# A change to a kernel

A Trainium2 kernel in raw Bass. Each change is traced through the code before it is run; then its result is given, and at the end why.

## The inputs

The reference program's inputs, by name, type and shape:

~~~text
x: float32 [8, 256, 256]
cond_1024: float32 [8, 256]
ctx_1024: float32 [8, 256, 256]
L0_xcond_q_mu: float32 [1, 1, 256]
L0_xcond_q_logsig: float32 [1, 1, 256]
L0_xcond_lnkv_g: float32 [256]
L0_xcond_lnkv_b: float32 [256]
L0_xcond_lnq_g: float32 [256]
L0_xcond_lnq_b: float32 [256]
L0_xcond_lnm_g: float32 [256]
L0_xcond_lnm_b: float32 [256]
L0_xcond_lnp_g: float32 [256]
L0_xcond_lnp_b: float32 [256]
L0_xcond_wk: float32 [256, 256]
L0_xcond_bk: float32 [256]
L0_xcond_wv: float32 [256, 256]
L0_xcond_bv: float32 [256]
L0_xcond_wq: float32 [256, 256]
L0_xcond_bq: float32 [256]
L0_xcond_wu: float32 [256, 256]
L0_xcond_bu: float32 [256]
L0_xcond_w1: float32 [256, 256]
L0_xcond_b1: float32 [256]
L0_xcond_w2: float32 [256, 256]
L0_xcond_b2: float32 [256]
L0_ffn_W_fc: float32 [1024, 256]
L0_ffn_ln_w: float32 [1024]
L0_ffn_ln_b: float32 [1024]
L0_ffn_W_proj: float32 [256, 1024]
~~~

## The kernel

This version passes the check below. Parts that the changes do not touch are left out, as marked.

~~~python
from contextlib import ExitStack
import concourse.bass as bass
from concourse import mybir
F32 = mybir.dt.float32
F16 = mybir.dt.float16
ALU = mybir.AluOpType
ACT = mybir.ActivationFunctionType
AX = mybir.AxisListType
B, N, K, D, H = 8, 256, 256, 256, 1024
ROUNDS = 3
P = 128
C2 = D // P
J2 = N // P
HT = H // P
HALF = 512
LOGIT_SCALE = float(D) ** 0.5
EPS_ATTN = 1e-8
LN_EPS = 1e-5
EPS_TERNARY = 1e-6
STEPS = 2 * B
LEAD = 7
WARM_UP = 11
SUM_STEP = 5
CHUNK = 2 * H * D // P // (ROUNDS - 1) // B
RING = 2
LOW, APPLY = (3, 2), (5, 3)
Q_STATS, Q_APPLY = 3, 2
STAT_SLOTS = 4 * 2 + 3 * B
COL = {name: C2 * i for i, name in enumerate(
    ["lnkv_g", "lnkv_b", "lnq_g", "lnm_g", "lnm_b", "bk", "bv", "b1"])}
COL_LNB = C2 * len(COL)
NCOL = COL_LNB + HT
ROW = {name: D * i for i, name in enumerate(["bu", "q_mu", "q_logsig", "lnp_g", "lnp_b", "b2"])}
ROWS_EARLY = 3 * D
ROW_LNW = D * len(ROW)
ROW_COND = ROW_LNW + H
NROW = ROW_COND + B * D
def build(nc, x, ctx_in, w_nat, w_tr, w_fc_t, w_proj_t, cols, rows, out):
    with ExitStack() as stack:
        def sb(name, shape, dt=F32):
            return stack.enter_context(nc.sbuf_tensor(name, [P] + shape, dt))
        def sem(name):
            return stack.enter_context(nc.semaphore(name))
        ps_t = [stack.enter_context(nc.psum_tensor(f"ps_t{i}", [P, HALF], F32)) for i in range(2)]
        ps_mid = [stack.enter_context(nc.psum_tensor(f"ps_mid{i}", [P, HALF], F32)) for i in range(2)]
        ps_low = [stack.enter_context(nc.psum_tensor(f"ps_low{i}", [P, 2, HALF], F32)) for i in range(2)]
        X = sb("X", [B, J2, D])
        S = sb("S", [B, J2, D])
        Y = sb("Y", [B, J2, D])
        XH = sb("XH", [B, J2, D])
        KT = sb("KT", [B, C2, N])
        V = sb("V", [B, J2, D + 2])
        XT = sb("XT", [2, C2, K])
        PR = sb("PR", [4, J2, K])
        GT = sb("GT", [4, C2, K])
        wn = sb("wn", [5, C2, D])
        wt = sb("wt", [3, C2, D])
        Wkq = sb("Wkq", [C2, D])
        Wvu = sb("Wvu", [C2, D])
        wf = sb("wf", [2 * H * D // P])
        w3 = sb("w3", [2 * H * D // P], F16)
        below = sb("below", [2, CHUNK])
        colv = sb("colv", [NCOL])
        rowv = sb("rowv", [NROW])
        vbias = sb("vbias", [J2, D])
        lnb_out = sb("lnb_out", [J2, D])
        ident = sb("ident", [P])
        ones = sb("ones", [P])
        bcol = sb("bcol", [C2, P])
        lnbh = sb("lnbh", [HT], F16)
        lnbl = sb("lnbl", [HT], F16)
        lnb_row = sb("lnb_row", [D])
        ckv = sb("ckv", [4, 1])
        kgain = sb("kgain", [C2])
        kbias = sb("kbias", [C2])
        b1fold = sb("b1fold", [C2])
        absum = sb("absum", [2])
        thr = sb("thr", [2, 2])
        nmax = sb("nmax", [B, J2])
        rsum = sb("rsum", [B, J2])
        rinv = sb("rinv", [B, J2])
        cinv = sb("cinv", [B, J2, 1])
        mhalf = sb("mhalf", [J2])
        cond_row = rowv[:, ROW_COND:].rearrange("p (b d) -> p b d", b=B)
        def row(name):
            return rowv[:, ROW[name]:ROW[name] + D]
        def col(name, c):
            return colv[:, COL[name] + c:COL[name] + c + 1]
        WK, WV, WU, W1, W2 = range(5)
        TK, TQ, TV = range(3)
        W1g = wt[:, TK]
        WfT = w3[:, 0:C2 * H].rearrange("p (c h) -> p c h", c=C2)
        WpT = w3[:, C2 * H:].rearrange("p (t d) -> p t d", t=HT)
        Gf = KT[:, :, :, :].rearrange("p b c n -> p (b c n)")[:, 0:2 * H].rearrange("p (r h) -> p r h", r=2)
        GC = KT[:, :, :, :].rearrange("p b c n -> p (b c n)")[:, 2 * H:4 * H].rearrange("p (r h) -> p r h", r=2)
        XR = PR[:, 0:2]
        vf = V[:, :, :, :].rearrange("p b j d -> p (b j d)")
        def halves(at, n):
            return vf[:, at:at + n // 2].bitcast(F16)
# ... lines 100 to 104 left out
        XTl = halves(C2 * N, 2 * C2 * N).rearrange("p (u c k) -> p u c k", u=2, c=C2)
        GTh = halves(2 * C2 * N, 2 * HT * P).rearrange("p (r t k) -> p r t k", r=2, t=HT)
        GTl = halves(2 * C2 * N + HT * P, 2 * HT * P).rearrange("p (r t k) -> p r t k", r=2, t=HT)
        ctx_in_sem = [sem(f"ctx_in{u}") for u in range(2)]
        x_in_sem = [sem(f"x_in{u}") for u in range(2)]
        cols_in = sem("cols_in")
        bu_in = sem("bu_in")
        rows_in = sem("rows_in")
        wkq_in = sem("wkq_in")
        wk_in = sem("wk_in")
        wvu_in = sem("wvu_in")
        mlp_in = sem("mlp_in")
        ffn_in = sem("ffn_in")
        stored = sem("stored")
        consts = sem("consts")
        stats_set = sem("stats_set")
        c_ready = sem("c_ready")
        w_prod = sem("w_prod")
        w_fold = sem("w_fold")
        cv_spread = sem("cv_spread")
        sig_ready = sem("sig_ready")
        xc_ready = sem("xc_ready")
        xq_ready = sem("xq_ready")
        xm_ready = sem("xm_ready")
        xf_ready = sem("xf_ready")
        x_scaled = sem("x_scaled")
        x_unit = sem("x_unit")
        y_half = sem("y_half")
        p_gained = sem("p_gained")
# ... lines 134 to 187 left out
        lnc, lnx = Norm("lnc", 2, xc_ready, 1), Norm("lnx", 2, x_unit, 1)
# ... lines 189 to 193 left out
        def flat(t, b):
            return t[:, b].rearrange("p j d -> p (j d)")
        def early(n):
            return isinstance(n, int) and n < 2
        def pairs(eng, step, start=0, lo=1, hi=B // 2 - 1):
            for b in range(start, 2 * lo):
                step(b, b % 2, b, None)
            with eng.Fori(lo, hi) as i:
                for u in range(2):
                    step(2 * i + u, u, None, None)
            for b in range(2 * hi, B):
                step(b, b % 2, None, b)
        def in_rounds(step):
            for s in range(LEAD):
                step(0, s, False)
            for t in range(ROUNDS - 1):
                for s in range(LEAD, STEPS + LEAD):
                    step(t, s, False)
            for s in range(LEAD, STEPS + LEAD):
                step(ROUNDS - 1, s, True)
        def item(t, s, lag, last):
            i = s - lag
            if i < 0 or (last and i >= STEPS):
                return None
            return t + (i // STEPS), (i // B) % 2, i % B
        def ring(t, half, b):
            return t * STEPS + (B + half * B + b)
        T_FFN = B + ROUNDS * STEPS
        FFN_STEP = STEPS
        def bn_rows(dve, ln, at, tiles):
            dve.sem_inc(dve_held, 1)
            for j in range(J2):
                dve.bn_stats(ln.st[:, at, j, 0:6], tiles[:, j]).then_inc(ln.stats_done, 1)
        def bn_sum(dve, ln, n, at):
            if ln.slots == 2 and not early(n):
                dve.wait_ge(ln.coef, n + (ln.base - 1))
            dve.wait_ge(ln.stats_done, J2 * n + J2)
            dve.sem_inc(dve_held, 1)
            for j in range(J2):
                dve.bn_aggr(ln.mv[:, at, j], ln.st[:, at, j]).then_inc(ln.moments, 1)
        def ln_coef(pool, ln, n, at, shift=True):
            if ln.slots == 2 and not early(n):
                pool.wait_ge(ln.used, n * ln.per_item + (ln.base - ln.per_item))
            pool.wait_ge(ln.moments, J2 * n + J2)
            if not shift:
                pool.tensor_tensor(ln.ab[:, at, 0], ln.mv[:, at, :, 1], mhalf[:], ALU.pow).then_inc(ln.coef, 1)
                return
            pool.tensor_tensor(ln.ab[:, at, 0], ln.mv[:, at, :, 1], mhalf[:], ALU.pow).then_inc(ln.chain, 1)
            pool.tensor_scalar(ln.nm[:, at], ln.mv[:, at, :, 0], -1.0, 0.0, ALU.mult, ALU.add).then_inc(ln.chain, 1)
            pool.wait_ge(ln.chain, n * 2 + 2)
            pool.tensor_tensor(ln.ab[:, at, 1], ln.nm[:, at], ln.ab[:, at, 0], ALU.mult).then_inc(ln.coef, 1)
        def ln_apply(act, ln, n, at, src, dst, ready):
            act.wait_ge(ln.coef, n + (1 + ln.base))
            for j in range(J2):
                last = act.activation(dst[:, j], src[:, j], ACT.Identity,
                                      bias=ln.ab[:, at, 1, j:j + 1], scale=ln.ab[:, at, 0, j:j + 1])
            last.then_inc(ready, 1)
        def centre_gain(dve, ln, n, at, src, dst, gain, done):
            dve.wait_ge(ln.moments, J2 * n + J2)
            for j in range(J2):
                dve.scalar_tensor_tensor(out=dst[:, j], in0=src[:, j], scalar=ln.mv[:, at, j, 0:1], in1=gain,
                                         op0=ALU.subtract, op1=ALU.mult).then_inc(done, 1)
        def blocks_t(pe, dst, src):
            for c in range(C2):
                for j in range(J2):
                    last = pe.transpose(dst[:, c * K + j * P:c * K + (j + 1) * P],
                                        src[:, j, c * P:(c + 1) * P], ident[:])
            last.then_inc(t_ready, 1)
        def product(pe, dst, lhs_t, rhs, n=D):
            for m in range(2):
                for c in range(2):
                    last = pe.matmul(dst(m), lhs_t[:, c, m * P:(m + 1) * P], rhs[:, c, 0:n],
                                     start=(c == 0), stop=(c == 1))
            return last
        def staged(t, s, lags, last):
            found = [item(t, s, lag, last) for lag in lags]
            return [it for half, it in enumerate(found) if it and it[1] == half]
        def side(ps):
            return lambda m: ps[:, m * D:(m + 1) * D]
        def copy_xt(act, s, u):
            act.wait_ge(t_ready, s + 1)
            act.wait_ge(mid_ready, s + 1)
            act.activation(XT[:, u].rearrange("p c k -> p (c k)"), ps_t[u][:], ACT.Copy).then_inc(t_copied, 1)
        FOLD_CK, FOLD_CV, FOLD_K, FOLD_V, FOLD_ALL = 3, 8, 10, 12, 15
        TERN_ALL = (ROUNDS - 1) * B
        block = stack.enter_context(nc.Block())
        @block.sync
        def _(sp):
            def load(dst, src, s, b):
                if b >= 2:
                    sp.wait_ge(s[b % 2], 16 * (b // 2))
                sp.dma_start(flat(dst, b), src[b]).then_inc(s[b % 2], 16)
            load(S, c_v, ctx_in_sem, 0)
            load(S, c_v, ctx_in_sem, 1)
            sp.wait_ge(wk_in, 16)
            for b in range(B):
                load(X, x_v, x_in_sem, b)
                if b + 2 < B:
                    load(S, c_v, ctx_in_sem, b + 2)
            sp.dma_start(wn[:, W1:W2 + 1].rearrange("p w c d -> p w (c d)"),
                         w_nat[3:5].rearrange("w p n -> p w n")).then_inc(mlp_in, 16)
            sp.dma_start(rowv[:, ROWS_EARLY:], rows[ROWS_EARLY:].rearrange("(a n) -> a n", a=1)
                         .broadcast_to([P, NROW - ROWS_EARLY])).then_inc(rows_in, 16)
            sp.dma_start(wf[:, 0:C2 * H], w_fc_t).then_inc(ffn_in, 16)
            sp.dma_start(wf[:, C2 * H:], w_proj_t).then_inc(ffn_in, 16)
            with sp.Fori(0, B) as b:
                sp.wait_ge(o_done, 2 * b + 2)
                sp.dma_start(o_v[b], flat(X, b)).then_inc(stored, 16)
            sp.wait_ge(stored, 16 * B)
        @block.gpsimd
        def _(pool):
            pool.memset(ident[:], 0.0).then_inc(consts, 1)
            pool.memset(ones[:], 1.0).then_inc(consts, 1)
            pool.memset(mhalf[:], -0.5).then_inc(consts, 1)
            pool.memset(V[:, :, :, D:D + 1], 1.0).then_inc(consts, 1)
            pool.wait_ge(consts, 1)
            pool.affine_select(out=ident[:], in_=ident[:], compare_op=ALU.not_equal, fill=1.0, base=0,
                               pattern=[[-1, P]], channel_multiplier=1).then_inc(consts, 1)
            pool.wait_ge(consts, 5)
            pool.sem_inc(lni.coef, RING)
            def prologue(b, u, first, last):
                if last is None:
                    ln_coef(pool, lnc, b + 2, u)
                if first is None:
                    ln_coef(pool, lni, b - 2, u)
                if last is None or last < B - 1:
                    ln_coef(pool, lnx, b + 1, 1 - u, shift=False)
                pool.wait_ge(x_unit, b + 1)
                pool.sem_inc(pool_held, 1)
                pool.tensor_tensor(Y[:, b, 1], XH[:, b, 1], row("q_mu"), ALU.add).then_inc(y_ready, J2)
            ln_coef(pool, lnc, 0, 0)
            ln_coef(pool, lnc, 1, 1)
            ln_coef(pool, lnx, 0, 0, shift=False)
            pairs(pool, prologue)
            def rstd_g(r, rt):
# ... lines 329 to 332 left out
                pool.tensor_scalar(grstd[:, rt, 0:1], qsum[:, rt, 0:1], qsum[:, rt, 1:2], H * LN_EPS,
                                   ALU.add, ALU.add).then_inc(g_chain, 1)
                pool.wait_ge(g_chain, 2 * r + 1)
                pool.tensor_tensor(grstd[:, rt, 1:2], grstd[:, rt, 0:1], mhalf[:, 0:1], ALU.pow).then_inc(g_chain, 1)
# ... lines 337 to 340 left out
            def ffn(b, u, rt, last=None):
                if rt == 0:
                    rstd_g(2 * b - 1, 1)
                else:
                    if last is None:
                        ln_coef(pool, lnf, b + 2, u, shift=False)
                    rstd_g(2 * b, 0)
                    pool.wait_ge(xf_ready, 2 * b + 2)
                    pool.sem_inc(pool_held, 1)
                    pool.tensor_tensor(flat(X, b), flat(X, b), lnb_out[:].rearrange("p j d -> p (j d)"),
                                       ALU.add).then_inc(x1_shifted, 1)
            def into_ffn(s):
                if s == FFN_STEP + 1:
                    pool.wait_ge(lnb_copied, 3)
                    ffn(0, 0, 1)
            def norm_coefs(t, s, last):
                for r, half, b in staged(t, s, LOW, last):
                    ln_coef(pool, lnp if half else lnm, r * B + b, b, shift=not half)
            def rounds(t, s, last):
                if s == 2 and t == 0 and not last:
                    pool.wait_ge(rows_in, 16)
                    for b in range(B):
                        pool.tensor_tensor(cond_row[:, b], cond_row[:, b], row("b2"), ALU.add).then_inc(c_ready, 1)
                    pool.wait_ge(c_ready, B)
                if t == 0 and not last and s < 2:
# ... lines 366 to 390 left out
                if it := item(t, s, 5, last):
                    r, half, b = it
                    if half == 0:
                        pool.wait_ge(xm_ready, r * B + (b + 1))
                        for j in range(J2):
                            pool.tensor_tensor(S[:, b, j], S[:, b, j], cond_row[:, b], ALU.add)\
                                .then_inc(s_shifted, 1)
                if last:
                    into_ffn(s)
            in_rounds(rounds)
            def both(b, u, first, last):
                ffn(b, u, 0, last)
                ffn(b, u, 1, last)
            pairs(pool, both, start=1)
            rstd_g(2 * B - 1, 1)
        @block.scalar
        def _(act):
            def load(dst, src, s):
                act.dma_start(dst, src).then_inc(s, 16)
            load(wt[:, TK:TQ + 1].rearrange("p w c d -> p w (c d)"), w_tr[0:2].rearrange("w p n -> p w n"), wkq_in)
            load(colv[:], cols, cols_in)
            load(wn[:, WK].rearrange("p c d -> p (c d)"), w_nat[0], wk_in)
            load(wn[:, WV:WU + 1].rearrange("p w c d -> p w (c d)"), w_nat[1:3].rearrange("w p n -> p w n"), wvu_in)
            load(wt[:, TV].rearrange("p c d -> p (c d)"), w_tr[2], wvu_in)
            load(rowv[:, 0:ROWS_EARLY], rows[0:ROWS_EARLY].rearrange("(a n) -> a n", a=1)
                 .broadcast_to([P, ROWS_EARLY]), bu_in)
            act.sem_inc(t_copied, RING)
            act.sem_inc(mid_read, 2 * RING)
            act.sem_inc(xq_ready, RING)
            ln_apply(act, lnc, 0, 0, S[:, 0], XR[:, 0], xc_ready)
            act.wait_ge(bu_in, 16)
            act.activation(row("q_logsig"), row("q_logsig"), ACT.Exp).then_inc(sig_ready, 1)
            copy_xt(act, 0, 0)
            ln_apply(act, lnc, 1, 1, S[:, 1], XR[:, 1], xc_ready)
            def prologue(b, u, first, last):
                if last is None or last < B - 1:
                    copy_xt(act, b + 1, 1 - u)
                if last is None:
                    ln_apply(act, lnc, b + 2, u, S[:, b + 2], XR[:, u], xc_ready)
                act.wait_ge(lnx.coef, b + 1)
                act.wait_ge(x_scaled, J2 * b + J2)
                act.activation(XH[:, b, 1], XH[:, b, 1], ACT.Copy, scale=lnx.ab[:, u, 0, 1:2]).then_inc(x_unit, 1)
                if first is None:
                    ln_apply(act, lni, b - 2, u, Y[:, b - 2], XH[:, b - 2], xq_ready)
                act.wait_ge(w_fold, FOLD_K)
                act.wait_ge(mid_ready, b + (1 + RING))
                for c in range(C2):
                    act.activation(KT[:, b, c], ps_mid[u][:, c * N:(c + 1) * N], ACT.Identity,
                                   bias=kbias[:, c:c + 1], scale=kgain[:, c:c + 1]).then_inc(mid_read, 1)
            pairs(act, prologue)
            def copy_high(b, u):
                act.wait_ge(t_ready, b + (T_FFN + 1))
                if not early(b):
                    act.wait_ge(f1_ready, 4 * b - 4)
                act.activation(XTh[:, u].rearrange("p c k -> p (c k)"), ps_t[0][:], ACT.Copy).then_inc(xth_ready, 1)
            def gelu_half(r, rt, h):
                act.wait_ge(f1_ready, 2 * r + (h + 1))
                if not early(r):
                    act.wait_ge(gc_done, 2 * r - 2)
                act.activation(Gf[:, rt, h * HALF:(h + 1) * HALF], ps_mid[h][:], ACT.Gelu,
                               accum_out=gsum[:, rt, h:h + 1]).then_inc(gelu_done, 1)
            def square_half(r, rt, h):
                act.wait_ge(gneg_ready, r + 1)
                if not early(r):
                    act.wait_ge(grstd_ready, r - 1)
                act.activation(flat(XH, 2 * rt + h), Gf[:, rt, h * HALF:(h + 1) * HALF], ACT.Square, bias=gneg[:, rt:rt + 1],
                               accum_out=qsum[:, rt, h:h + 1]).then_inc(sq_done, 1)
            def high_half(r, rt, h):
                act.wait_ge(tg_ready, 2 * r + (h + 1))
                if not early(r):
                    act.wait_ge(o_ready, r - 1)
                act.activation(GTh[:, rt, 4 * h:4 * h + 4].rearrange("p t k -> p (t k)"), ps_low[rt][:, h],
                               ACT.Copy).then_inc(gth_ready, 1)
            def ffn(b, u, rt, last=None):
                r = 2 * b + rt
                gelu_half(r, rt, 0)
                gelu_half(r, rt, 1)
                if not (isinstance(r, int) and r == 0):
                    high_half(r - 1, 1 - rt, 0)
                    high_half(r - 1, 1 - rt, 1)
                square_half(r, rt, 0)
                square_half(r, rt, 1)
                if rt == 0 and (last is None or last < B - 1):
                    copy_high(b + 1, 1 - u)
            def into_ffn(s):
                if s == STEPS - 1:
                    copy_high(0, 0)
                if s in (FFN_STEP, FFN_STEP + 1):
                    ffn(0, 0, s - FFN_STEP)
            def apply_norms(t, s, last):
                for r, half, b in staged(t, s, APPLY, last):
                    if half == 0:
                        ln_apply(act, lnm, r * B + b, b, S[:, b], XH[:, b], xm_ready)
                    else:
                        act.wait_ge(lnp.coef, r * B + (b + 1))
                        act.wait_ge(p_gained, r * (J2 * B) + (J2 * b + J2))
                        for j in range(J2):
                            act.activation(XH[:, b, j], XH[:, b, j], ACT.Copy, scale=lnp.ab[:, b, 0, j:j + 1])\
                                .then_inc(p_scaled, 1)
# ... lines 490 to 529 left out
            def both(b, u, first, last):
                ffn(b, u, 0, last)
                ffn(b, u, 1, last)
# ... lines 533 to 536 left out
        def _(dve):
# ... lines 538 to 541 left out
            def rows_c(b, u):
                dve.wait_ge(ctx_in_sem[u], 8 * b + (16 - 8 * u))
                bn_rows(dve, lnc, u, S[:, b])
            def rows_x(b, u):
                dve.wait_ge(x_in_sem[u], 8 * b + (16 - 8 * u))
                bn_rows(dve, lnx, u, X[:, b])
            def rows_y(b, u):
                dve.wait_ge(y_half, b + 1)
                dve.wait_ge(y_ready, J2 * b + J2)
                bn_rows(dve, lni, u, Y[:, b])
            for b in range(2):
                rows_c(b, b)
                bn_sum(dve, lnc, b, b)
            dve.wait_ge(cols_in, 16)
            dve.wait_ge(w_prod, 1)
            for c in range(C2):
                dve.tensor_scalar(Wkq[:, c], ps_mid[0][:, c * D:(c + 1) * D], col("lnkv_g", c), None,
                                  ALU.mult).then_inc(w_fold, 1)
            dve.wait_ge(w_prod, 2)
            dve.tensor_tensor(ckv[:, 0:2, 0], ps_low[0][:, 0, 0:2], colv[:, COL["bk"]:COL["bk"] + 2],
                              ALU.add).then_inc(w_fold, 1)
            for c in range(C2):
                dve.tensor_scalar(kgain[:, c:c + 1], col("lnq_g", c), LOGIT_SCALE, None, ALU.mult).then_inc(w_fold, 1)
            dve.wait_ge(w_prod, 3)
            for c in range(C2):
                dve.tensor_scalar(Wvu[:, c], ps_mid[1][:, c * D:(c + 1) * D], col("lnkv_g", c), None,
                                  ALU.mult).then_inc(w_fold, 1)
            dve.wait_ge(w_prod, 4)
            dve.tensor_tensor(ckv[:, 2:4, 0], ps_low[0][:, 1, 0:2], colv[:, COL["bv"]:COL["bv"] + 2],
                              ALU.add).then_inc(w_fold, 1)
            dve.wait_ge(w_fold, FOLD_CV)
            dve.wait_ge(consts, 5)
            for c in range(C2):
                dve.tensor_scalar(bcol[:, c], ones[:], ckv[:, 2 + c], None, ALU.mult).then_inc(cv_spread, 1)
            dve.wait_ge(w_prod, 5)
            for c in range(C2):
                dve.tensor_scalar(kbias[:, c:c + 1], ps_low[1][:, 0, c:c + 1], col("lnq_g", c), LOGIT_SCALE,
                                  ALU.mult, ALU.mult).then_inc(w_fold, 1)
            rows_x(0, 0)
            bn_sum(dve, lnx, 0, 0)
            dve.wait_ge(bu_in, 16)
            dve.wait_ge(w_prod, 6)
            for j in range(J2):
                dve.tensor_tensor(vbias[:, j], ps_low[1][:, 1, 0:D], row("bu"), ALU.add).then_inc(w_fold, 1)
            dve.wait_ge(sig_ready, 1)
            def prologue(b, u, first, last):
                if last is None:
                    rows_c(b + 2, u)
                if first is None:
                    rows_y(b - 2, u)
                if last is None:
                    bn_sum(dve, lnc, b + 2, u)
                if last is None or last < B - 1:
                    rows_x(b + 1, 1 - u)
                if first is None:
                    bn_sum(dve, lni, b - 2, u)
                centre_gain(dve, lnx, b, u, X[:, b], XH[:, b], row("q_logsig"), x_scaled)
                if last is None or last < B - 1:
                    bn_sum(dve, lnx, b + 1, 1 - u)
                dve.wait_ge(low_ready, b + 1)
                if isinstance(b, int) and b == 0:
                    dve.wait_ge(w_fold, FOLD_V)
                dve.tensor_tensor(V[:, b, :, 0:D], ps_low[u][:, 0].rearrange("p (j d) -> p j d", j=J2), vbias[:],
                                  ALU.add).then_inc(low_read, 2)
                dve.wait_ge(lnx.coef, b + 1)
                dve.wait_ge(x_scaled, J2 * b + J2)
                dve.scalar_tensor_tensor(out=Y[:, b, 0], in0=XH[:, b, 0], scalar=lnx.ab[:, u, 0, 0:1],
                                         in1=row("q_mu"), op0=ALU.mult, op1=ALU.add).then_inc(y_half, 1)
            pairs(dve, prologue)
            def w1_fold():
                dve.wait_ge(mlp_in, 16)
                for c in range(C2):
                    dve.tensor_scalar(W1g[:, c], wn[:, W1, c], col("lnm_g", c), None, ALU.mult).then_inc(w_fold, 1)
                dve.wait_ge(w_prod, 7)
                dve.tensor_tensor(b1fold[:], ps_low[0][:, 1, 0:2], colv[:, COL["b1"]:COL["b1"] + 2],
                                  ALU.add).then_inc(w_fold, 1)
                dve.tensor_copy(lnbh[:], colv[:, COL_LNB:COL_LNB + HT]).then_inc(lnb_parts, 1)
                dve.wait_ge(lnb_parts, 1)
                dve.tensor_tensor(lnbl[:], colv[:, COL_LNB:COL_LNB + HT], lnbh[:], ALU.subtract).then_inc(lnb_parts, 1)
            def stats_f(b, u):
                dve.wait_ge(x1_ready, J2 * b + J2)
                bn_rows(dve, lnf, u, X[:, b])
                bn_sum(dve, lnf, b, u)
            def apply_f(b, u):
                dve.wait_ge(lnf.coef, b + 1)
                if not early(b):
                    dve.wait_ge(t_ready, b + (T_FFN - 1))
                for j in range(J2):
                    dve.tensor_scalar(XR[:, u, j], X[:, b, j], lnf.mv[:, u, j, 0:1], lnf.ab[:, u, 0, j:j + 1],
                                      ALU.subtract, ALU.mult).then_inc(xf_ready, 1)
            def low_parts(b, u):
                dve.wait_ge(xth_ready, b + 1)
                if not early(b):
                    dve.wait_ge(f1_ready, 4 * b - 4)
                dve.tensor_tensor(XTl[:, u].rearrange("p c k -> p (c k)"), ps_t[0][:],
                                  XTh[:, u].rearrange("p c k -> p (c k)"), ALU.subtract).then_inc(xtl_ready, 1)
            def centre(r, rt):
# ... lines 639 to 641 left out
                dve.tensor_scalar(gneg[:, rt:rt + 1], gsum[:, rt, 0:1], gsum[:, rt, 1:2], -1.0 / H,
                                  ALU.add, ALU.mult).then_inc(gneg_ready, 1)
                if not early(r):
                    dve.wait_ge(tg_ready, 2 * r - 2)
                dve.wait_ge(gneg_ready, r + 1)
                for h in range(2):
                    dve.scalar_tensor_tensor(out=GC[:, rt, h * HALF:(h + 1) * HALF],
                                             in0=Gf[:, rt, h * HALF:(h + 1) * HALF], scalar=gneg[:, rt:rt + 1],
                                             in1=rowv[:, ROW_LNW + h * HALF:ROW_LNW + (h + 1) * HALF],
                                             op0=ALU.add, op1=ALU.mult).then_inc(gc_done, 1)
            def low_half(r, rt, h):
                dve.wait_ge(gth_ready, 2 * r + (h + 1))
                if not early(r):
                    dve.wait_ge(o_ready, r - 1)
                dve.tensor_tensor(GTl[:, rt, 4 * h:4 * h + 4].rearrange("p t k -> p (t k)"), ps_low[rt][:, h],
                                  GTh[:, rt, 4 * h:4 * h + 4].rearrange("p t k -> p (t k)"), ALU.subtract)\
                   .then_inc(gtl_ready, 1)
            def result(b, r, rt, ps=ps_t[1]):
                dve.wait_ge(o_ready, r + 1)
                dve.wait_ge(grstd_ready, r + 1)
                dve.wait_ge(x1_shifted, b + 1)
                dve.scalar_tensor_tensor(out=X[:, b, rt], in0=ps[:, 0:D], scalar=grstd[:, rt, 2:3],
                                         in1=X[:, b, rt], op0=ALU.mult, op1=ALU.add).then_inc(o_done, 1)
            def ffn(b, u, rt, last=None):
                r = 2 * b + rt
# ... lines 667 to 679 left out
            def into_ffn(s):
                for b in range(2 * (s - LEAD), min(2 * (s - LEAD) + 2, B)):
                    for j in range(J2):
                        dve.tensor_tensor(X[:, b, j], X[:, b, j], row("lnp_b"), ALU.add).then_inc(x_shifted, 1)
                if s == STEPS - 4:
                    dve.wait_ge(lnb_prod, 1)
                    dve.tensor_copy(lnb_row[0:1, :], ps_low[0][0:1, 1, 0:D]).then_inc(lnb_copied, 1)
                if s == STEPS - 2:
                    dve.wait_ge(lnb_prod, 2)
                    for j in range(J2):
                        dve.tensor_copy(lnb_out[:, j], ps_low[0][:, 1, D:2 * D]).then_inc(lnb_copied, 1)
                if s in (STEPS - 4, STEPS - 2):
                    k = (s - STEPS + 4) // 2
# ... lines 693 to 700 left out
            def rounds(t, s, last):
# ... lines 702 to 704 left out
                def sum_q():
                    if at_q:
                        bn_sum(dve, lnq, (at_q[0] - 1) * B + at_q[2], at_q[2])
# ... lines 708 to 717 left out
                if it := item(t, s, 2, last):
                    r, half, b = it
                    if half == 0:
                        dve.wait_ge(rinv_ready, r * B + (b + 1))
                        for j in range(J2):
                            dve.tensor_scalar(PR[:, b % 4, j], PR[:, b % 4, j], rinv[:, b, j:j + 1], EPS_ATTN,
                                              ALU.mult, ALU.add).then_inc(attn_ready, 1)
                if at_q:
                    r, half, b = at_q
# ... lines 727 to 740 left out
                for at, (r, half, b) in enumerate(tail):
# ... lines 742 to 745 left out
                    if half == 0:
# ... lines 747 to 751 left out
                        for j in range(J2):
                            dve.scalar_tensor_tensor(out=S[:, b, j], in0=ps[:, j, 0:D], scalar=cinv[:, b, j],
                                                     in1=Y[:, b, j], op0=ALU.mult, op1=ALU.add).then_inc(low_read, 1)
                        ln = lnm
                    else:
                        dve.wait_ge(s_shifted, r * (J2 * B) + (J2 * b + J2))
                        dve.tensor_tensor(flat(S, b), ps[:, 0], flat(S, b), ALU.add).then_inc(low_read, 2)
                        if fold:
                            ternary_below(part, cut)
# ... lines 761 to 768 left out
                if head and s == SUM_STEP:
                    dve.tensor_scalar(thr[:, 0], ps_low[0][:, 1, D + 2:D + 4], 1.0 / (H * D), EPS_TERNARY,
                                      ALU.mult, ALU.add).then_inc(thr_ready, 1)
                    dve.wait_ge(thr_ready, 1)
                    dve.tensor_scalar(thr[:, 1], thr[:, 0], -0.5, None, ALU.mult).then_inc(thr_ready, 1)
                    dve.wait_ge(thr_ready, 2)
                    dve.tensor_scalar(thr[:, 0], thr[:, 1], -1.0, None, ALU.mult).then_inc(thr_ready, 1)
                    dve.wait_ge(thr_ready, 3)
                if head and s == 1:
# ... lines 778 to 780 left out
            def ternary_below(n, cut):
                dve.tensor_scalar(below[:, n % 2], wf[:, cut], thr[:, 1, n // B:n // B + 1], None, ALU.is_lt)\
                   .then_inc(below_ready, 1)
            def ternary_above(n, cut):
                dve.wait_ge(below_ready, n + 1)
                dve.scalar_tensor_tensor(out=w3[:, cut], in0=wf[:, cut], scalar=thr[:, 0, n // B:n // B + 1],
                                         in1=below[:, n % 2], op0=ALU.is_gt, op1=ALU.subtract).then_inc(tern_ready, 1)
            in_rounds(rounds)
            def both(b, u, first, last):
                ffn(b, u, 0, last)
                ffn(b, u, 1, last)
            pairs(dve, both, start=1)
            for h in range(2):
                low_half(2 * B - 1, 1, h)
            result(B - 1, 2 * B - 2, 0)
            result(B - 1, 2 * B - 1, 1, ps_t[0])
        @block.tensor
        def _(pe):
            pe.sem_inc(mid_ready, RING)
            def column(dst, w, v):
                for m in range(C2):
                    for c in range(C2):
                        last = pe.matmul(dst[:, m:m + 1], w[:, c, m * P:(m + 1) * P], v(c),
                                         start=(c == 0), stop=(c == C2 - 1))
                return last
            def context_t(b, u):
                pe.wait_ge(xc_ready, b + 1)
                pe.wait_ge(t_copied, b + 1)
                blocks_t(pe, ps_t[u], XR[:, u])
            pe.wait_ge(consts, 2)
            for _ in range(WARM_UP):
                pe.matmul(ps_t[1][:, 0:P], ones[:], ones[:], start=True, stop=True)
            pe.wait_ge(wkq_in, 16)
            product(pe, side(ps_mid[0]), wt[:, TK], wt[:, TQ]).then_inc(w_prod, 1)
            pe.wait_ge(cols_in, 16)
            pe.wait_ge(wk_in, 16)
            column(ps_low[0][:, 0], wn[:, WK], lambda c: col("lnkv_b", c)).then_inc(w_prod, 1)
            pe.wait_ge(wvu_in, 32)
            product(pe, side(ps_mid[1]), wt[:, TV], wn[:, WU]).then_inc(w_prod, 1)
            column(ps_low[0][:, 1], wn[:, WV], lambda c: col("lnkv_b", c)).then_inc(w_prod, 1)
            pe.wait_ge(consts, 5)
            context_t(0, 0)
            pe.wait_ge(w_fold, FOLD_CK)
            column(ps_low[1][:, 0], wt[:, TQ], lambda c: ckv[:, c]).then_inc(w_prod, 1)
            pe.wait_ge(cv_spread, 2)
            for c in range(C2):
                last = pe.matmul(ps_low[1][:, 1, 0:D], bcol[:, c], wn[:, WU, c], start=(c == 0), stop=(c == C2 - 1))
            last.then_inc(w_prod, 1)
            def keys_values(b, u):
                pe.wait_ge(t_copied, b + (1 + RING))
                if isinstance(b, int) and b == 0:
                    pe.wait_ge(w_fold, FOLD_V)
                pe.wait_ge(low_read, 2 * b + 2)
                product(pe, side(ps_low[u][:, 0]), XT[:, u], Wvu).then_inc(low_ready, 1)
                pe.wait_ge(mid_read, 2 * b + 2)
                product(pe, side(ps_mid[u]), Wkq, XT[:, u]).then_inc(mid_ready, 1)
            def prologue(b, u, first, last):
                if last is None or last < B - 1:
                    context_t(b + 1, 1 - u)
                keys_values(b, u)
            pairs(pe, prologue)
            pe.wait_ge(mlp_in, 16)
            pe.wait_ge(low_read, 2 * (B - 1) + 2 * RING)
            column(ps_low[0][:, 1], wn[:, W1], lambda c: col("lnm_b", c)).then_inc(w_prod, 1)
            def rows_t(b, u):
                pe.wait_ge(xf_ready, 2 * b + 2)
                if isinstance(b, int) and b == 0:
                    pe.wait_ge(t_copied, T_FFN + RING)
                else:
                    pe.wait_ge(xtl_ready, b)
                blocks_t(pe, ps_t[0], XR[:, u])
            def fc(b, u, r, rt):
                if rt == 0:
                    pe.wait_ge(xtl_ready, b + 1)
                for h in range(2):
                    if isinstance(r, int) and r == 0:
                        pe.wait_ge(mid_read, 2 * T_FFN + 2 * RING)
                    else:
                        pe.wait_ge(gelu_done, 2 * r + (h - 1))
                    parts = [(c, part) for c in range(C2) for part in (XTh, XTl)]
# ... lines 861 to 877 left out
            def proj(r, rt, ps=ps_t[1]):
                pe.wait_ge(gtl_ready, 2 * r + 2)
                if ps is ps_t[1] and not (isinstance(r, int) and r == 0):
                    pe.wait_ge(o_done, r)
                for k in range(HT):
                    for part in (GTh, GTl):
                        last = pe.matmul(ps[:, 0:D], part[:, rt, k], WpT[:, k],
                                         start=(k == 0 and part is GTh), stop=(k == HT - 1 and part is GTl))
                last.then_inc(o_ready, 1)
            def ffn(b, u, rt, last=None):
                r = 2 * b + rt
                first = isinstance(b, int) and b == 0
                fc(b, u, r, rt)
                if rt == 1 or not first:
                    hidden_t(r - 1, 1 - rt)
                if rt == 0 and (last is None or last < B - 1):
                    rows_t(b + 1, 1 - u)
                if not first:
                    proj(r - 2, rt)
# ... lines 897 to 913 left out
            def rounds(t, s, last):
# ... lines 915 to 922 left out
                if it := item(t, s, 1, last):
# ... lines 924 to 927 left out
                    if half == 0:
                        product(pe, side(ps_mid[b % 2]), KT[:, b], XT[:, b % 2]).then_inc(mid_ready, 1)
                    else:
                        product(pe, side(ps_mid[b % 2]), W1g, XT[:, b % 2]).then_inc(mid_ready, 1)
                for r, half, b in staged(t, s, LOW, last):
                    n = ring(r, half, b)
                    ps = ps_low[b % 2]
                    if half == 0:
                        pe.wait_ge(attn_ready, r * (J2 * B) + (J2 * b + J2))
                        pe.wait_ge(low_read, 2 * n + 2)
                        if t == 0 and s == 3 and not last:
                            pe.wait_ge(w_fold, FOLD_ALL)
                        if t == 0 and s == SUM_STEP and not last:
                            pe.wait_ge(mag_ready, 2)
                            pe.matmul(ps[:, 1, D + 2:D + 4], ones[:], absum[:], start=True, stop=True)
                        product(pe, lambda m: ps[:, m, 0:D + 1], PR[:, b % 4], V[:, b], D + 1).then_inc(low_ready, 1)
                    else:
                        pe.wait_ge(mid_read, 2 * n + (2 + 2 * RING))
                        pe.wait_ge(low_read, 2 * n + 2)
                        product(pe, side(ps[:, 0]), GT[:, b % 4], wn[:, W2]).then_inc(low_ready, 1)
                if last:
                    into_ffn(s)
            in_rounds(rounds)
            def both(b, u, first, last):
                ffn(b, u, 0, last)
                ffn(b, u, 1, last)
# ... lines 954 to 957 left out
def kernel(**inputs):
    import numpy as np
    import concourse.bacc as bacc
    from concourse.bass_utils import run_bass_kernel_spmd
    g = {k: np.asarray(v) for k, v in inputs.items()}
    xc = {k[len("L0_xcond_"):]: v for k, v in g.items() if k.startswith("L0_xcond_")}
    def tiles(w):
        r, c = w.shape
        return w.reshape(r // P, P, c).transpose(1, 0, 2).reshape(P, -1)
    def columns(v):
        return v.reshape(-1, P).T
    arrays = {
        "x": g["x"],
        "ctx": g["ctx_1024"],
        "w_nat": np.stack([tiles(xc[n]) for n in ("wk", "wv", "wu", "w1", "w2")]),
        "w_tr": np.stack([tiles(xc[n].T) for n in ("wk", "wq", "wv")]),
        "w_fc_t": tiles(g["L0_ffn_W_fc"].T),
        "w_proj_t": tiles(g["L0_ffn_W_proj"].T),
        "cols": np.concatenate([columns(xc[n]) for n in COL] + [columns(g["L0_ffn_ln_b"])], axis=1),
        "rows": np.concatenate([xc[n].reshape(-1) for n in ROW] + [g["L0_ffn_ln_w"], g["cond_1024"].reshape(-1)]),
    }
    arrays = {k: np.ascontiguousarray(v) for k, v in arrays.items()}
    nc = bacc.Bacc("TRN2", target_bir_lowering=False, num_devices=1)
    aps = [nc.dram_tensor(k, v.shape, mybir.dt.from_np(v.dtype), kind="ExternalInput").ap() for k, v in arrays.items()]
    out = nc.dram_tensor("out", g["x"].shape, F32, kind="ExternalOutput").ap()
# ... lines 983 to 986 left out
~~~

## The check

Each version is built for the chip and then run in the instruction-level simulator with its race detector on. The run must end, and the outputs must be finite and agree with the reference within bounds. A version can fail by a data race, a semaphore race, a deadlock, NaN or inf, wrong values, a read of memory that it has not written, or a refusal by the build. The simulator fills memory that was never written with NaN and refuses most reads of bytes that still belong to an earlier tile. The race detector takes semaphore waits and drains, with what follows from them, as order. Queue order serves between TensorE's matmuls and transposes, except in the row-tile case below; on another engine it does not order a compute instruction's write after an earlier compute instruction's read, whatever the distance. It also counts as data races, when nothing orders them, two engines on one PSUM bank and 32-partition quadrant, reads included; two matmuls from different row tiles of one tiling mode into one bank and quadrant; and two Pool instructions in which different Q7 cores both read or both write the same 16 partitions, the cores being counted from each operand's start partition. A wait on an engine's compute instruction covers its earlier compute instructions. Most reads of SBUF or PSUM bytes last written under another tensor's name are refused, padding included.

## Change 1, to the kernel above

~~~diff
--- before.py
+++ after.py
@@ -53,7 +53,8 @@
         XT = sb("XT", [2, C2, K])
         PR = sb("PR", [4, J2, K])
         GT = sb("GT", [4, C2, K])
-        wn = sb("wn", [5, C2, D])
+        wn = sb("wn", [3, C2, D])
+        raw = sb("raw", [2, C2, D])
         wt = sb("wt", [3, C2, D])
         Wkq = sb("Wkq", [C2, D])
         Wvu = sb("Wvu", [C2, D])
@@ -66,11 +67,10 @@
         lnb_out = sb("lnb_out", [J2, D])
         ident = sb("ident", [P])
         ones = sb("ones", [P])
-        bcol = sb("bcol", [C2, P])
+        spread = sb("spread", [2 * C2, P])
         lnbh = sb("lnbh", [HT], F16)
         lnbl = sb("lnbl", [HT], F16)
         lnb_row = sb("lnb_row", [D])
-        ckv = sb("ckv", [4, 1])
         kgain = sb("kgain", [C2])
         kbias = sb("kbias", [C2])
         b1fold = sb("b1fold", [C2])
@@ -86,7 +86,7 @@
             return rowv[:, ROW[name]:ROW[name] + D]
         def col(name, c):
             return colv[:, COL[name] + c:COL[name] + c + 1]
-        WK, WV, WU, W1, W2 = range(5)
+        WU, W1, W2 = range(3)
         TK, TQ, TV = range(3)
         W1g = wt[:, TK]
         WfT = w3[:, 0:C2 * H].rearrange("p (c h) -> p c h", c=C2)
@@ -111,8 +111,9 @@
         bu_in = sem("bu_in")
         rows_in = sem("rows_in")
         wkq_in = sem("wkq_in")
-        wk_in = sem("wk_in")
-        wvu_in = sem("wvu_in")
+        wv_in = sem("wv_in")
+        wu_in = sem("wu_in")
+        raw_ready = sem("raw_ready")
         mlp_in = sem("mlp_in")
         ffn_in = sem("ffn_in")
         stored = sem("stored")
@@ -121,7 +122,7 @@
         c_ready = sem("c_ready")
         w_prod = sem("w_prod")
         w_fold = sem("w_fold")
-        cv_spread = sem("cv_spread")
+        spread_ready = sem("spread_ready")
         sig_ready = sem("sig_ready")
         xc_ready = sem("xc_ready")
         xq_ready = sem("xq_ready")
@@ -274,7 +275,7 @@
             act.wait_ge(t_ready, s + 1)
             act.wait_ge(mid_ready, s + 1)
             act.activation(XT[:, u].rearrange("p c k -> p (c k)"), ps_t[u][:], ACT.Copy).then_inc(t_copied, 1)
-        FOLD_CK, FOLD_CV, FOLD_K, FOLD_V, FOLD_ALL = 3, 8, 10, 12, 15
+        FOLD_W, FOLD_K, FOLD_V, FOLD_ALL = 6, 8, 10, 13
         TERN_ALL = (ROUNDS - 1) * B
         block = stack.enter_context(nc.Block())
         @block.sync
@@ -285,13 +286,13 @@
                 sp.dma_start(flat(dst, b), src[b]).then_inc(s[b % 2], 16)
             load(S, c_v, ctx_in_sem, 0)
             load(S, c_v, ctx_in_sem, 1)
-            sp.wait_ge(wk_in, 16)
+            sp.wait_ge(wv_in, 16)
             for b in range(B):
                 load(X, x_v, x_in_sem, b)
                 if b + 2 < B:
                     load(S, c_v, ctx_in_sem, b + 2)
             sp.dma_start(wn[:, W1:W2 + 1].rearrange("p w c d -> p w (c d)"),
-                         w_nat[3:5].rearrange("w p n -> p w n")).then_inc(mlp_in, 16)
+                         w_nat[1:3].rearrange("w p n -> p w n")).then_inc(mlp_in, 16)
             sp.dma_start(rowv[:, ROWS_EARLY:], rows[ROWS_EARLY:].rearrange("(a n) -> a n", a=1)
                          .broadcast_to([P, NROW - ROWS_EARLY])).then_inc(rows_in, 16)
             sp.dma_start(wf[:, 0:C2 * H], w_fc_t).then_inc(ffn_in, 16)
@@ -409,14 +410,23 @@
                 act.dma_start(dst, src).then_inc(s, 16)
             load(wt[:, TK:TQ + 1].rearrange("p w c d -> p w (c d)"), w_tr[0:2].rearrange("w p n -> p w n"), wkq_in)
             load(colv[:], cols, cols_in)
-            load(wn[:, WK].rearrange("p c d -> p (c d)"), w_nat[0], wk_in)
-            load(wn[:, WV:WU + 1].rearrange("p w c d -> p w (c d)"), w_nat[1:3].rearrange("w p n -> p w n"), wvu_in)
-            load(wt[:, TV].rearrange("p c d -> p (c d)"), w_tr[2], wvu_in)
+            load(wt[:, TV].rearrange("p c d -> p (c d)"), w_tr[2], wv_in)
+            load(wn[:, WU].rearrange("p c d -> p (c d)"), w_nat[0], wu_in)
             load(rowv[:, 0:ROWS_EARLY], rows[0:ROWS_EARLY].rearrange("(a n) -> a n", a=1)
                  .broadcast_to([P, ROWS_EARLY]), bu_in)
             act.sem_inc(t_copied, RING)
             act.sem_inc(mid_read, 2 * RING)
             act.sem_inc(xq_ready, RING)
+            def copy_raw(i):
+                act.wait_ge(w_prod, i + 1)
+                act.activation(raw[:, i].rearrange("p c d -> p (c d)"), ps_mid[i][:], ACT.Copy).then_inc(raw_ready, 1)
+            act.wait_ge(cols_in, 16)
+            act.wait_ge(consts, 2)
+            for c in range(C2):
+                act.activation(spread[:, c], ones[:], ACT.Copy, scale=col("lnkv_b", c)).then_inc(spread_ready, 1)
+                act.activation(spread[:, C2 + c], ones[:], ACT.Copy, scale=col("bv", c)).then_inc(spread_ready, 1)
+            copy_raw(0)
+            copy_raw(1)
             ln_apply(act, lnc, 0, 0, S[:, 0], XR[:, 0], xc_ready)
             act.wait_ge(bu_in, 16)
             act.activation(row("q_logsig"), row("q_logsig"), ACT.Exp).then_inc(sig_ready, 1)
@@ -553,36 +563,23 @@
                 rows_c(b, b)
                 bn_sum(dve, lnc, b, b)
             dve.wait_ge(cols_in, 16)
-            dve.wait_ge(w_prod, 1)
+            dve.wait_ge(raw_ready, 1)
             for c in range(C2):
-                dve.tensor_scalar(Wkq[:, c], ps_mid[0][:, c * D:(c + 1) * D], col("lnkv_g", c), None,
+                dve.tensor_scalar(Wkq[:, c], raw[:, 0, c], col("lnkv_g", c), None,
                                   ALU.mult).then_inc(w_fold, 1)
-            dve.wait_ge(w_prod, 2)
-            dve.tensor_tensor(ckv[:, 0:2, 0], ps_low[0][:, 0, 0:2], colv[:, COL["bk"]:COL["bk"] + 2],
-                              ALU.add).then_inc(w_fold, 1)
             for c in range(C2):
                 dve.tensor_scalar(kgain[:, c:c + 1], col("lnq_g", c), LOGIT_SCALE, None, ALU.mult).then_inc(w_fold, 1)
+            dve.wait_ge(raw_ready, 2)
+            for c in range(C2):
+                dve.tensor_scalar(Wvu[:, c], raw[:, 1, c], col("lnkv_g", c), None,
+                                  ALU.mult).then_inc(w_fold, 1)
+            rows_x(0, 0)
+            bn_sum(dve, lnx, 0, 0)
             dve.wait_ge(w_prod, 3)
-            for c in range(C2):
-                dve.tensor_scalar(Wvu[:, c], ps_mid[1][:, c * D:(c + 1) * D], col("lnkv_g", c), None,
-                                  ALU.mult).then_inc(w_fold, 1)
-            dve.wait_ge(w_prod, 4)
-            dve.tensor_tensor(ckv[:, 2:4, 0], ps_low[0][:, 1, 0:2], colv[:, COL["bv"]:COL["bv"] + 2],
-                              ALU.add).then_inc(w_fold, 1)
-            dve.wait_ge(w_fold, FOLD_CV)
-            dve.wait_ge(consts, 5)
-            for c in range(C2):
-                dve.tensor_scalar(bcol[:, c], ones[:], ckv[:, 2 + c], None, ALU.mult).then_inc(cv_spread, 1)
-            dve.wait_ge(w_prod, 5)
             for c in range(C2):
                 dve.tensor_scalar(kbias[:, c:c + 1], ps_low[1][:, 0, c:c + 1], col("lnq_g", c), LOGIT_SCALE,
                                   ALU.mult, ALU.mult).then_inc(w_fold, 1)
-            rows_x(0, 0)
-            bn_sum(dve, lnx, 0, 0)
             dve.wait_ge(bu_in, 16)
-            dve.wait_ge(w_prod, 6)
-            for j in range(J2):
-                dve.tensor_tensor(vbias[:, j], ps_low[1][:, 1, 0:D], row("bu"), ALU.add).then_inc(w_fold, 1)
             dve.wait_ge(sig_ready, 1)
             def prologue(b, u, first, last):
                 if last is None:
@@ -598,9 +595,12 @@
                 centre_gain(dve, lnx, b, u, X[:, b], XH[:, b], row("q_logsig"), x_scaled)
                 if last is None or last < B - 1:
                     bn_sum(dve, lnx, b + 1, 1 - u)
+                if isinstance(b, int) and b == 0:
+                    dve.wait_ge(w_prod, 4)
+                    for j in range(J2):
+                        dve.tensor_tensor(vbias[:, j], ps_low[1][:, 1, 0:D], row("bu"), ALU.add).then_inc(w_fold, 1)
+                    dve.wait_ge(w_fold, FOLD_V)
                 dve.wait_ge(low_ready, b + 1)
-                if isinstance(b, int) and b == 0:
-                    dve.wait_ge(w_fold, FOLD_V)
                 dve.tensor_tensor(V[:, b, :, 0:D], ps_low[u][:, 0].rearrange("p (j d) -> p j d", j=J2), vbias[:],
                                   ALU.add).then_inc(low_read, 2)
                 dve.wait_ge(lnx.coef, b + 1)
@@ -612,7 +612,7 @@
                 dve.wait_ge(mlp_in, 16)
                 for c in range(C2):
                     dve.tensor_scalar(W1g[:, c], wn[:, W1, c], col("lnm_g", c), None, ALU.mult).then_inc(w_fold, 1)
-                dve.wait_ge(w_prod, 7)
+                dve.wait_ge(w_prod, 5)
                 dve.tensor_tensor(b1fold[:], ps_low[0][:, 1, 0:2], colv[:, COL["b1"]:COL["b1"] + 2],
                                   ALU.add).then_inc(w_fold, 1)
                 dve.tensor_copy(lnbh[:], colv[:, COL_LNB:COL_LNB + HT]).then_inc(lnb_parts, 1)
@@ -797,11 +797,12 @@
         @block.tensor
         def _(pe):
             pe.sem_inc(mid_ready, RING)
-            def column(dst, w, v):
+            def column(dst, *pairs):
                 for m in range(C2):
-                    for c in range(C2):
-                        last = pe.matmul(dst[:, m:m + 1], w[:, c, m * P:(m + 1) * P], v(c),
-                                         start=(c == 0), stop=(c == C2 - 1))
+                    for i, (w, v) in enumerate(pairs):
+                        for c in range(C2):
+                            last = pe.matmul(dst[:, m:m + 1], w[:, c, m * P:(m + 1) * P], v(c),
+                                             start=(i + c == 0), stop=(i == len(pairs) - 1 and c == C2 - 1))
                 return last
             def context_t(b, u):
                 pe.wait_ge(xc_ready, b + 1)
@@ -812,26 +813,30 @@
                 pe.matmul(ps_t[1][:, 0:P], ones[:], ones[:], start=True, stop=True)
             pe.wait_ge(wkq_in, 16)
             product(pe, side(ps_mid[0]), wt[:, TK], wt[:, TQ]).then_inc(w_prod, 1)
-            pe.wait_ge(cols_in, 16)
-            pe.wait_ge(wk_in, 16)
-            column(ps_low[0][:, 0], wn[:, WK], lambda c: col("lnkv_b", c)).then_inc(w_prod, 1)
-            pe.wait_ge(wvu_in, 32)
+            pe.wait_ge(wv_in, 16)
+            pe.wait_ge(wu_in, 16)
             product(pe, side(ps_mid[1]), wt[:, TV], wn[:, WU]).then_inc(w_prod, 1)
-            column(ps_low[0][:, 1], wn[:, WV], lambda c: col("lnkv_b", c)).then_inc(w_prod, 1)
             pe.wait_ge(consts, 5)
             context_t(0, 0)
-            pe.wait_ge(w_fold, FOLD_CK)
-            column(ps_low[1][:, 0], wt[:, TQ], lambda c: ckv[:, c]).then_inc(w_prod, 1)
-            pe.wait_ge(cv_spread, 2)
-            for c in range(C2):
-                last = pe.matmul(ps_low[1][:, 1, 0:D], bcol[:, c], wn[:, WU, c], start=(c == 0), stop=(c == C2 - 1))
-            last.then_inc(w_prod, 1)
+            pe.wait_ge(cols_in, 16)
+            pe.wait_ge(raw_ready, 1)
+            column(ps_low[1][:, 0], (wt[:, TQ], lambda c: col("bk", c)), (raw[:, 0], lambda c: col("lnkv_b", c)))\
+                .then_inc(w_prod, 1)
+            def value_bias():
+                pe.wait_ge(raw_ready, 2)
+                pe.wait_ge(spread_ready, 2 * C2)
+                rhs = [raw[:, 1, c] for c in range(C2)] + [wn[:, WU, c] for c in range(C2)]
+                for i in range(2 * C2):
+                    last = pe.matmul(ps_low[1][:, 1, 0:D], spread[:, i], rhs[i], start=(i == 0), stop=(i == 2 * C2 - 1))
+                last.then_inc(w_prod, 1)
             def keys_values(b, u):
                 pe.wait_ge(t_copied, b + (1 + RING))
-                if isinstance(b, int) and b == 0:
-                    pe.wait_ge(w_fold, FOLD_V)
+                if isinstance(b, int) and b < 2:
+                    pe.wait_ge(w_fold, FOLD_K if b else FOLD_W)
                 pe.wait_ge(low_read, 2 * b + 2)
                 product(pe, side(ps_low[u][:, 0]), XT[:, u], Wvu).then_inc(low_ready, 1)
+                if isinstance(b, int) and b == 0:
+                    value_bias()
                 pe.wait_ge(mid_read, 2 * b + 2)
                 product(pe, side(ps_mid[u]), Wkq, XT[:, u]).then_inc(mid_ready, 1)
             def prologue(b, u, first, last):
@@ -841,7 +846,7 @@
             pairs(pe, prologue)
             pe.wait_ge(mlp_in, 16)
             pe.wait_ge(low_read, 2 * (B - 1) + 2 * RING)
-            column(ps_low[0][:, 1], wn[:, W1], lambda c: col("lnm_b", c)).then_inc(w_prod, 1)
+            column(ps_low[0][:, 1], (wn[:, W1], lambda c: col("lnm_b", c))).then_inc(w_prod, 1)
             def rows_t(b, u):
                 pe.wait_ge(xf_ready, 2 * b + 2)
                 if isinstance(b, int) and b == 0:
@@ -969,7 +974,7 @@
     arrays = {
         "x": g["x"],
         "ctx": g["ctx_1024"],
-        "w_nat": np.stack([tiles(xc[n]) for n in ("wk", "wv", "wu", "w1", "w2")]),
+        "w_nat": np.stack([tiles(xc[n]) for n in ("wu", "w1", "w2")]),
         "w_tr": np.stack([tiles(xc[n].T) for n in ("wk", "wq", "wv")]),
         "w_fc_t": tiles(g["L0_ffn_W_fc"].T),
         "w_proj_t": tiles(g["L0_ffn_W_proj"].T),
~~~

### Trace

1. The hunks in order.
- `wn` shrinks to [3,2,256]; new `raw` [2,2,256].
- `bcol` becomes `spread` [4,128]; `ckv` goes.
- `WU, W1, W2 = 0, 1, 2`.
- Semaphores `wv_in`, `wu_in`, `raw_ready`, `spread_ready` replace `wk_in`, `wvu_in`, `cv_spread`.
- FOLD_W, K, V, ALL = 6, 8, 10, 13.
- SP waits on `wv_in`, and loads `w_nat[1:3]` into `wn[:, 1:3]`.
- ScalarE: new loads, four `spread` writes, `copy_raw` from `ps_mid[0]` and `ps_mid[1]`.
- VectorE: `Wkq`, `Wvu` read `raw`; `kbias` waits on `w_prod` 3; `vbias` moves into `prologue(0)`; `w1_fold` waits on `w_prod` 5.
- TensorE: `column` takes pairs; `kbias` comes from `wt[TQ]` and `raw[0]`; `value_bias` writes `ps_low[1][:, 1]` inside `keys_values(0)`; new `w_fold` waits.
- Host: `w_nat` = wu, w1, w2.

2. Space and indices. `wn` loses 4096 bytes a partition and `raw` adds 4096; `spread` adds 1024, `ckv` frees 16. The growth is about 1 KiB, and the total cannot be formed because lines 134 to 187 are left out. `w_nat[0]` is wu, loaded to `wn[:, WU]`; `w_nat[1:3]` is w1, w2. These agree with the host list.

3. Counts. `w_prod`: product into `ps_mid[0]` 1, into `ps_mid[1]` 2, key column 3, `value_bias` 4, W1 column 5. All come from TensorE, whose matmuls complete in program order by the Trainium skill, "PSUM — Partial Sum Buffer". `w_fold` in VectorE order: `Wkq` 1-2, `kgain` 3-4, `Wvu` 5-6, `kbias` 7-8, `vbias` 9-10, `W1g` 11-12, `b1fold` 13. All four constants match. `spread_ready` ends at 4 and the wait is `2 * C2` = 4. `wv_in` and `wu_in` each carry one DMA, waited at 16.

4. Values. `raw[:, 0][p, m, d]` is (Wk·Wqᵀ)[m·128+p, d]. The old column was Wq(Wkᵀ·b + bk). The new one is Wq·bk plus raw0ᵀ·b = Wq·Wkᵀ·b, the same sum. For values the old row was (Wvᵀ·b + bv)ᵀ·Wu. The new pairs are `spread[0..1]` (lnkv_b) with `raw[:, 1, c]` = Wv·Wu, and `spread[2..3]` (bv) with `wn[:, WU, c]`, which gives the same row. In `column`, `start=(i + c == 0)` opens the group for m = 0, which ends after four matmuls before m = 1 starts. Only one group is open in the bank at a time.

5. Operands. Three of the passing kernel's forms are reused: `ACT.Copy` with a pointer scale from SBUF, an fp32 PSUM read by ScalarE, fp32 SBUF matmul operands of 128 partitions. The `scale` is a [128,1] fp32 slice of `colv`, legal for an activation. `spread` is written after `cols_in` 16 and `consts` 2; the second Pool increment is the `ones` memset. All four `spread` slices and both `raw` halves (512 elements each) are written before the waits `spread_ready` 4, `raw_ready` 1 and 2 let a reader through.

6. `ps_mid` reuse. `keys_values(0)` overwrites `ps_mid[0]` after TensorE's own `pe.wait_ge(raw_ready, 1)`. `keys_values(1)` overwrites `ps_mid[1]` after `value_bias`'s `pe.wait_ge(raw_ready, 2)`. Both ScalarE reads are therefore finished. `Wkq` and `Wvu` are covered by `w_fold` 6 at b = 0. The `KT` activation waits `FOLD_K` = 8, covering `kgain` and `kbias`.

7. `ps_low[1]` has two banks: `[:, 0]` and `[:, 1]`, 512 fp32 each. Bank 0 holds the key column, read by `kbias` (`w_fold` 7-8), and is overwritten in `keys_values(1)` after `w_fold` 8: closed by `FOLD_K if b`. Bank 1 is written by `value_bias`, read by `vbias` after `w_prod` 4. Can `value_bias` collide with the `kbias` read? These are different banks. Can `keys_values(1)` collide with the `vbias` read? It writes bank 0 only. The next writer of bank 1 is in the rounds, behind `low_read` waits that count the `V` adds, which VectorE issues after `dve.wait_ge(w_fold, FOLD_V)`; W1 column's wait `low_read` ≥ 18 already lies past the first of them.

8. `ps_low[0][:, 0]` no longer holds a column, so `keys_values(0)` has no earlier reader to wait for. Its wait is `low_read` ≥ 2 at b = 0, before any `V` add. The printed W1 wait, 2·7 + 2·RING = 18, exceeds 8 adds × 2 = 16, so a seed exists. With the seed 2·RING = 4, as for `mid_read`, b waits for add b−2 (2b+2 = 4 + 2(b−1)), and 18 means adds 0..6, the last on `ps_low[0]`. The seeding line lies in the left-out lines 538 to 541 or elsewhere and is untouched. At b = 1 the wait of 4 passes on the seed; b = 3 needs 8, add 1; b = 7 needs 16, add 5.

9. Deadlock? TensorE: products 1 and 2 need only DMAs and `consts`. ScalarE's `copy_raw(0)`, `copy_raw(1)` need `w_prod` 1 and 2, then `ln_apply(lnc, 0)` needs `lnc.coef`, fed by VectorE's `rows_c`/`bn_sum`, which precede its `raw_ready` wait. `context_t(0)` needs `xc_ready` 1, which then arrives. The key column gives `w_prod` 3, and `kbias` follows. VectorE's earlier `rows_x(0, 0)` needs X[0], which SP loads after `wv_in`. TensorE `prologue(0)`: `context_t(1)` needs `xc_ready` 2 and `t_copied` 2 (seeded); `keys_values(0)` needs `t_copied` 3 from `copy_xt(0)`, and `w_fold` 6. `value_bias` then runs with no dependence on VectorE's prologue, so `w_prod` 4 arrives. ScalarE's `FOLD_K` wait is met before VectorE's prologue. No cycle.

10. The trips. `pairs` runs b = 0, 1 as integers, the `Fori` for b = 2..5, then 6, 7. So the `isinstance` branches fire for b = 0 and 1 only where intended, and inside the loop neither appears. For b ≥ 2, `vbias` reads stay behind the b = 0 wait at 10.

11. Removed waits. `dve.wait_ge(consts, 5)` goes. It guarded `ones` for `bcol`, which VectorE no longer reads. Does VectorE read other constants? `ident` and the ones column of `V` are read by TensorE, which keeps `consts` 5. VectorE writes `V[:, b, :, 0:D]`, disjoint from the memset column D, and after `low_ready`, downstream of TensorE's wait. `W1g` overwrites `wt[:, TK]`, read only by product 1, ordered through `raw_ready`. TensorE's `cols_in` wait now stands directly before its first `colv` read. `row("bu")` is still behind `bu_in`. `vbias` has no earlier access.

12. Neighbours on ScalarE. The `spread` writes and `raw` writes touch fresh, disjoint bytes; `ln_apply` follows on other tensors. SP's `wv_in` wait is pacing only, met by a single DMA.

13. Left out: the call of `w1_fold` and parts of `rounds`; any literal `w_fold` or `w_prod` count there is unseen, and the diff shows no hunk for one.

14. Weighing. Counts, values and orderings agree on the printed lines. The riskiest new access is the overwrite of `ps_low[1][:, 0]` in `keys_values(1)` while the bias banks are in use; `pe.wait_ge(w_fold, FOLD_K if b else FOLD_W)` closes it, and `vbias` reads the other bank. The remaining risks are the extra kilobyte of SBUF and unseen lines. The version is expected to pass.

Verdict before the run: it passes the check (chance of passing: 85 in 100).

### Result

The version passed the check. It also gave the right result on a Trainium2 chip.

## Why change 1 passed

A near version failed with a data race:

~~~text
PsumBankConflict: PSUM bank conflict (core 0): Activation READ(ps_mid0) and the earlier DVE READ(ps_mid0) both use PSUM bank 2, partitions 0-31, and nothing orders them: the earlier instruction is DVE instruction #12 and engine Activation is only synchronized with DVE instructions through #0.
[cut]
~~~

From that version to this one:

~~~diff
--- before.py
+++ after.py
@@ -564,13 +564,13 @@
                 bn_sum(dve, lnc, b, b)
             dve.wait_ge(cols_in, 16)
-            dve.wait_ge(w_prod, 1)
+            dve.wait_ge(raw_ready, 1)
             for c in range(C2):
-                dve.tensor_scalar(Wkq[:, c], ps_mid[0][:, c * D:(c + 1) * D], col("lnkv_g", c), None,
+                dve.tensor_scalar(Wkq[:, c], raw[:, 0, c], col("lnkv_g", c), None,
                                   ALU.mult).then_inc(w_fold, 1)
             for c in range(C2):
                 dve.tensor_scalar(kgain[:, c:c + 1], col("lnq_g", c), LOGIT_SCALE, None, ALU.mult).then_inc(w_fold, 1)
-            dve.wait_ge(w_prod, 2)
+            dve.wait_ge(raw_ready, 2)
             for c in range(C2):
-                dve.tensor_scalar(Wvu[:, c], ps_mid[1][:, c * D:(c + 1) * D], col("lnkv_g", c), None,
+                dve.tensor_scalar(Wvu[:, c], raw[:, 1, c], col("lnkv_g", c), None,
                                   ALU.mult).then_inc(w_fold, 1)
             rows_x(0, 0)
~~~

The new `copy_raw` gives ScalarE a read of `ps_mid[0]` and `ps_mid[1]`, banks that VectorE alone read for `Wkq` and `Wvu` in the kernel before the change. The check counts two engines on one PSUM bank and quadrant as a race, reads included. The Trainium skill, "PSUM — Partial Sum Buffer", reports the same collision on trn2 for a ScalarE read beside a VectorE read.

The near version kept VectorE on `ps_mid[0][:, c * D:(c + 1) * D]` behind `dve.wait_ge(w_prod, 1)`. `copy_raw(0)` waits on the same count, `act.wait_ge(w_prod, i + 1)`, so both readers are ordered after the matmul but not with each other. The message shows this: "Activation READ(ps_mid0) and the earlier DVE READ(ps_mid0) both use PSUM bank 2", with Activation synchronized with DVE only "through #0". The pair is likely `copy_raw(0)` and a `Wkq` scaling, DVE instruction #12. `Wvu` and `copy_raw(1)` had the same form on `ps_mid[1]`; the printed message does not reach them.

This version has VectorE read SBUF instead, `raw[:, 0, c]` after `dve.wait_ge(raw_ready, 1)` and `raw[:, 1, c]` after `dve.wait_ge(raw_ready, 2)`. ScalarE is then the only reader of those two products, and TensorE overwrites them only after its own `raw_ready` waits. The chip run also gave the right result.

The trace in hindsight. Steps 5 to 7 decided it: `raw` is read behind `raw_ready`, and `ps_mid` and `ps_low[1][:, 0]` are overwritten behind `raw_ready` and `w_fold` 8. The trace noted that `Wkq` and `Wvu` read `raw`, but never named the two-reader bank conflict this avoids. Step 11 says `W1g` overwrites `wt[:, TK]`; `W1g = wt[:, TK]` confirms it. No printed count proved false. Step 8 guessed the `low_read` seed of 4, and step 7's ordering of bank 1 leans on that guess and on left-out parts of `rounds`. Steps 2 and 13 rested on left-out lines. The pass settles the SBUF space and the unseen counts.

To carry over. When a change adds a second engine as reader of a PSUM tile, list every reader of that bank: two waits on the same producer count do not order ScalarE and VectorE with each other, so on a shared bank and quadrant one must be ordered after the other, directly or through another engine's waits, or read an SBUF copy.
